# A change to a kernel

A Trainium2 kernel in raw Bass. Each change is traced through the code before it is run; then its result is given, and at the end why.

## The inputs

The reference program's inputs, by name, type and shape:

~~~text
x: float32 [6250, 256]
src: int32 [106250]
dst: int32 [106250]
edge_attr_16: float32 [106250, 16]
edge_attr_4: float32 [106250, 4]
edge_attr_64: float32 [106250, 64]
L0_gnn_W_up0: float32 [64, 64]
L0_gnn_W_up1: float32 [64, 64]
L0_gnn_M1: float32 [16, 64]
L0_gnn_M2: float32 [64, 64]
L0_gnn_M3: float32 [64, 64]
L0_gnn_M4: float32 [64, 256]
L0_gnn_W_lin0: float32 [64, 64]
L0_gnn_W_lin1: float32 [64, 64]
L0_gnn_Wsc0: float32 [64, 64]
L0_gnn_Wsc1: float32 [64, 64]
L0_gnn_Wc0: float32 [64, 5]
L0_gnn_Wc1: float32 [64, 4]
L0_gnn_WB0: float32 [64, 64]
L0_gnn_WB1: float32 [64, 64]
L0_gnn_gamma0: float32 [64]
L0_gnn_beta0: float32 [64]
L0_gnn_gamma1: float32 [64]
L1_gnn_W_src: float32 [256, 256]
L1_gnn_gamma: float32 [256]
L1_gnn_beta: float32 [256]
L2_gnn_W: float32 [256, 256]
L2_gnn_W_e: float32 [64, 256]
L2_gnn_att_src: float32 [8, 32]
L2_gnn_att_dst: float32 [8, 32]
L2_gnn_att_edge: float32 [8, 32]
L2_gnn_bias: float32 [256]
L2_gnn_gamma: float32 [256]
L2_gnn_beta: float32 [256]
L3_gnn_W: float32 [256, 256]
L3_gnn_att_src: float32 [8, 32]
L3_gnn_att_dst: float32 [8, 32]
L3_gnn_bias: float32 [256]
L3_gnn_gamma: float32 [256]
L3_gnn_beta: float32 [256]
~~~

## The kernel

This version passes the check below. Parts that the changes do not touch are left out, as marked.

~~~python
from contextlib import ExitStack
import numpy as np
import concourse.bass as bass
from concourse import mybir
F32 = mybir.dt.float32
BF16 = mybir.dt.bfloat16
I32 = mybir.dt.int32
ALU = mybir.AluOpType
ACT = mybir.ActivationFunctionType
AX = mybir.AxisListType
DVE = mybir.EngineType.DVE
PE = mybir.EngineType.PE
ds = bass.ds
P = 128
N, E, D = 6250, 106250, 256
NT = 49
LN = N - (NT - 1) * P
NP = NT * P
# ... lines 19 to 23 left out
SP_ = Z * P
C = 64
H, CH = 8, 32
HW = CH + 1
TW = H * HW
G = 7
NG = NT // G
# ... lines 31 to 34 left out
U = 16
# ... lines 36 to 38 left out
UC = 8
# ... lines 40 to 42 left out
LW = 4 * P + 1
HQ = H // 4
HD = 2 * HQ * (U + 1) + P + 1
KP = U + 16
class Count:
    def __init__(self, sem):
        self.sem, self.base, self.n = sem, 0, 0
    def inc(self, ins, by=1):
# ... lines 51 to 58 left out
    es = ExitStack()
# ... lines 60 to 109 left out
def known(eng, value):
    return value if isinstance(value, int) else eng.lower_val(value)
def reach(eng, sem, value):
    if not isinstance(value, int) or value > 0:
        eng.wait_ge(sem, value)
class Net:
    pass
def tiles(ap):
    return ap.rearrange("(t p) f -> p t f", p=P)
# ... lines 119 to 126 stand in the diff
            return es.enter_context(nc.sbuf_tensor(tag + name, shape, F32))
        KP = 2 * H
        self.ow = TW + KP if att else width
        self.w = sb("w", [P, 2, width // 2 if split else self.ow])
        self.raw = sb("raw", [P, G, 6])
# ... lines 132 to 138 stand in the diff
            self.vec = sb("vec", [P, 2, D])
            self.prod = sb("prod", [P, 2, 2, D])
            self.kept = sb("kept", [P, NT, KP])
            self.rest = sb("rest", [P, 2, NT, H])
        self.psT = es.enter_context(nc.psum_tensor(tag + "psT", [P, 2, 512], F32))
        self.psO = es.enter_context(nc.psum_tensor(tag + "psO", [P, 2, 512], F32))
        self.stores = [self.S["st0"], self.S["st1"]]
    def load(self, eng, load_weights):
# ... lines 147 to 151 left out
    def moments(self, v, t):
        nc, S, b = self.nc, self.S, t % 2
# ... lines 154 to 156 left out
        v.wait_ge(S["st"], t + 1)
        for g in range(G):
            ins = nc.vector.bn_aggr(self.mv[:, b, g, :], self.raw[:, g, :])
        ins.then_inc(S["ag"], 1)
        v.wait_ge(S["ag"], t + 1)
        nc.vector.tensor_scalar(self.var[:, b, :], self.mv[:, b, :, 1], EPS, None, ALU.add).then_inc(S["ep"], 1)
    def root(self, a, t):
        a.wait_ge(self.S["ep"], t + 1)
        self.nc.scalar.activation(self.std[:, t % 2, :], self.var[:, t % 2, :], ACT.Sqrt).then_inc(self.S["sq"], 1)
    def norm(self, v, t):
        nc, S, k, at = self.nc, self.S, self.k, slice(t * G, (t + 1) * G)
        v.wait_ge(S["sq"], t + 1)
        nc.vector.reciprocal(k.rstd[:, at], self.std[:, t % 2, :]).then_inc(S["rc"], 1)
        v.wait_ge(S["rc"], 2 * t + 1)
        nc.vector.scalar_tensor_tensor(out=k.shift[:, at], in0=self.mv[:, t % 2, :, 0], scalar=-1.0, in1=k.rstd[:, at],
                                       op0=ALU.mult, op1=ALU.mult).then_inc(S["rc"], 1)
    def work(self, a, n):
# ... lines 174 to 180 stand in the diff
            nc.scalar.activation(hv[:, C:D].rearrange("p (x c) -> p x c", x=3),
                                 xv[:, C:D].rearrange("p (c x) -> p x c", x=3), ACT.Relu, bias=sh, scale=sc
                                 ).then_inc(S["h"], 1)
        else:
            nc.scalar.activation(hv, xv, ACT.Relu, bias=sh, scale=sc).then_inc(S["h"], 1)
    def turn(self, pe, n):
# ... lines 187 to 193 stand in the diff
        eng.wait_ge(self.S["tr"], n + 1)
        reach(eng, self.S["mm"], n - 1)
        to, of = self.hT[:, n % 2, :, :].rearrange("p q c -> p (q c)"), self.psT[:, n % 2, 0:2 * P]
        if scalar:
            self.nc.scalar.activation(to, of, ACT.Copy).then_inc(self.S["ht"], 1)
        else:
            self.nc.vector.tensor_copy(to, of).then_inc(self.S["ht"], 1)
    def multiply(self, pe, n):
        nc, b = self.nc, n % 2
        pe.wait_ge(self.S["ht"], n + 1)
# ... lines 204 to 212 left out
    def evacuate(self, a, n):
        nc, S, t = self.nc, self.S, n // G
        a.wait_ge(S["mm"], n + 1)
# ... lines 216 to 227 left out
    def store(self, eng, t):
        eng.wait_ge(self.S["o"], (t + 1) * G)
# ... lines 230 to 236 stand in the diff
        nc, S, w = self.nc, self.S, self.w
        v.wait_ge(S["w"], 16 * 4)
        def of_heads(q):
            return w[:, q, 0:TW].rearrange("p (h c) -> p h c", c=HW)
        for q in range(2):
            for a in range(2):
                nc.vector.tensor_tensor(self.prod[:, q, a, :].rearrange("p (h c) -> p h c", c=CH), of_heads(q)[:, :, 0:CH],
                                        self.vec[:, a, :].rearrange("p (h c) -> p h c", c=CH), ALU.mult
                                        ).then_inc(S["sum"], 1)
        v.wait_ge(S["sum"], 4)
        for q in range(2):
            for to, a in ((of_heads(q)[:, :, CH], 0), (w[:, q, TW:TW + H], 1), (w[:, q, TW + H:TW + 2 * H], 0)):
                nc.vector.tensor_reduce(to, self.prod[:, q, a, :].rearrange("p (h c) -> p h c", c=CH), AX.X, ALU.add
                                        ).then_inc(S["fold"], 1)
# ... lines 251 to 270 left out
def prepare(nc, k, load_weights):
    names = ["ld", "pd", "fill", "pool", "lf", "cnt", "c", "tile", "step", "gx", "gs", "f", "tr", "ev", "mt", "me", "ms",
             "ml", "nx", "pn", "sc", "sl", "st", "hd", "v", "ct", "cv", "pa", "xl", "xt", "tl", "fx"]
    soft = ["gd", "gr"] + [n + str(b) for n in "ge" for b in range(3)]
    es, s = scope(nc, ["prep_" + n for n in names] + ["p0" + n for n in Projection.names],
                  [("prep_" + n, k.gathered.pop()) for n in soft])
    with es:
        S = {n: s["prep_" + n] for n in names + soft}
        def sb(name, shape, dt=F32):
            return es.enter_context(nc.sbuf_tensor("prep_" + name, shape, dt))
# ... lines 281 to 318 left out
        row = sb("row", [1, SP_])
# ... lines 320 to 332 left out
        pj = Projection(nc, k, "p0", s, es, [(k.table, 0, D), (k.skip, D, D)], 2 * D, split=True)
        block = es.enter_context(nc.Block())
        @block.sync
        def _(sp):
            rows_of = "(q r p) -> q r p"
# ... lines 338 to 434 left out
        def _(a):
            a.dma_start(k.x[:, 0:NT - 1, :], tiles(k.x_in[0:(NT - 1) * P, :])).then_inc(S["xl"], 16)
            a.wait_ge(S["fill"], 5)
            a.wait_ge(pj.S["fold"], 1)
            a.dma_start(k.x[0:LN, NT - 1, :], k.x_in[(NT - 1) * P:N, :]).then_inc(S["xt"], 16)
            pj.load(a, load_weights)
            pj.root(a, 0)
            pj.root(a, 1)
            for n in range(NT + 2):
                if n < NT:
                    pj.work(a, n)
                if n >= 2:
                    pj.evacuate(a, n - 2)
                    if (n - 2) % G == G - 1:
                        pj.store(a, (n - 2) // G)
                if n % G == 3 and 2 <= n // G + 1 < NG:
                    pj.root(a, n // G + 1)
# ... lines 452 to 470 left out
                nc.tensor.transpose(ps[2][:, 64:64 + NB], usew[:, :], k.ident[0:NB, 0:NB]).then_inc(S["tr"], 1)
# ... lines 472 to 487 left out
        def _(v):
# ... lines 489 to 492 left out
            def each(t, n, m):
                return t.unsqueeze(n).broadcast_to(m)
# ... lines 495 to 549 left out
            nc.vector.tensor_copy(relb[:, :, :], rel[:, :, :]).then_inc(S["sc"], 1)
# ... lines 551 to 593 left out
            K = U + 1
# ... lines 595 to 623 left out
def project(nc, k, tag, load_weights, weight_loads, outputs, width, att=None, self_score=False):
    es, s = scope(nc, [tag + n for n in Projection.names])
    with es:
        pj = Projection(nc, k, tag, s, es, outputs, width, att=att, self_score=self_score)
        S = pj.S
        block = es.enter_context(nc.Block())
        @block.sync
        def _(sp):
            pj.load(sp, load_weights)
            for t in range(NG):
                pj.store(sp, t)
            pj.stored(sp)
        @block.scalar
        def _(a):
            pj.root(a, 0)
            for n in range(NT + 2):
                if n < NT:
                    pj.work(a, n)
                if n >= 2:
                    pj.evacuate(a, n - 2)
                if n % G == 1 and n // G + 1 < NG:
                    pj.root(a, n // G + 1)
        @block.tensor
        def _(pe):
            pe.wait_ge(S["w"], 16 * (weight_loads + (2 if att else 0)))
            if att:
                pe.wait_ge(S["fold"], 6)
            for n in range(NT + 1):
                if n < NT:
                    pj.turn(pe, n)
                if n >= 1:
                    pj.multiply(pe, n - 1)
        @block.vector
        def _(v):
            pj.moments(v, 0)
            pj.norm(v, 0)
            pj.moments(v, 1)
            if att:
                pj.fold(v)
            for n in range(NT):
                pj.copy(v, n)
                t = n // G
                if n % G == 2 and t + 1 < NG:
                    pj.norm(v, t + 1)
                if n % G == 4 and t + 2 < NG:
                    pj.moments(v, t + 2)
                if att and n % G == 5 and t >= 1:
                    pj.keep(v, t - 1)
            if att:
                pj.keep(v, NG - 1)
                pj.scores(v)
def aggregate(nc, k, tag, w_e, att_edge):
    names = ["idx0", "idx1", "idx2", "idx3", "sel", "off", "ha", "hb", "acc", "cl", "go", "deg", "w", "wz", "v",
             "lf0", "lf1", "lf2", "lf3", "fe", "ev", "es0", "es1", "es2", "es3"]
    es, s = scope(nc, [tag + n for n in names], [(tag + n, k.gathered.pop()) for n in ("gat0", "gat1", "gat2", "gat3")])
    with es:
        S = {n: s[tag + n] for n in names + ["gat0", "gat1", "gat2", "gat3"]}
        def sb(name, shape, dt=F32):
            return es.enter_context(nc.sbuf_tensor(tag + name, shape, dt))
        def pt(name, shape):
            return es.enter_context(nc.psum_tensor(tag + name, shape, F32))
# ... lines 685 to 690 left out
        sel = [sb(f"sel{b}", [P, U2, P]) for b in range(4)]
# ... lines 692 to 696 left out
        fold = sb("fold", [P, H])
# ... lines 698 to 701 left out
        block = es.enter_context(nc.Block())
# ... lines 703 to 717 left out
        def _(sp):
            for o in (0, 1):
                sp.dma_start(we[o * C:(o + 1) * C, :], w_e).then_inc(S["w"], 16)
            sp.dma_start(av[:, :], att_edge.rearrange("h c -> (h c)").partition_broadcast(P)).then_inc(S["w"], 16)
            def load(t, c, i, left):
                b, n = c % 4, turns(c, i)
                if later(n):
                    sp.wait_ge(r_sem[b], n * per)
                sp.dma_start(idx[b][:, :], k.src_of[:, ds(t * U2, U2)]).then_inc(i_sem[b], 16)
                if left and later(n):
                    sp.wait_ge(S["ha"], t - 3)
                if left and not (isinstance(t, int) and t == NF - 1):
                    sp.dma_start(f[b][:, :, :], tiles(k.attr[ds(t * (EU * P), EU * P), :])).then_inc(f_sem[b], 16)
                elif left:
                    whole = FT - t * EU
                    sp.dma_start(f[b][:, 0:whole, :], tiles(k.attr[t * EU * P:FT * P, :])).then_inc(f_sem[b], 16)
                    sp.dma_start(f[b][0:LE, whole, :], k.attr[FT * P:E, :]).then_inc(f_sem[b], 16)
            eras(sp, load)
        @block.gpsimd
        def _(g):
            def gather(t, c, i, left):
                b, n = c % 4, turns(c, i)
                g.wait_ge(i_sem[b], n * 16 + 16)
                for u in range(U2):
                    if u % Q == 0:
                        if later(n):
                            g.wait_ge(S["hb" if u else "ha"], t - 1)
                        g.sem_inc(S["go"], 1)
                    g.indirect_dma_start(rows[b][:, u, 0:D], None, k.table,
                                         bass.IndirectOffsetOnAxis(ap=idx[b][:, u:u + 1], axis=0)
                                         ).then_inc(r_sem[b], 16)
            eras(g, gather)
# ... lines 750 to 863 left out
def convolve(nc, k, tag):
# ... lines 865 to 867 left out
    es, s = scope(nc, [tag + n for n in names], [(tag + n, k.gathered.pop()) for n in gats])
    QB = UC // 2
    EC = QB * P
    with es:
        S = {n: s[tag + n] for n in names + gats}
        def sb(name, shape, dt=F32):
            return es.enter_context(nc.sbuf_tensor(tag + name, shape, dt))
        def pt(name, shape):
            return es.enter_context(nc.psum_tensor(tag + name, shape, F32))
        idx = [sb(f"idx{b}", [P, UC], I32) for b in range(2)]
        rbf = [sb(f"rbf{b}", [P, UC, 16]) for b in range(2)]
        sh = [sb(f"sh{b}", [P, UC, 4]) for b in range(2)]
        rows = [sb(f"rows{b}", [P, 2, 4, D]) for b in range(2)]
        sel = [sb(f"sel{b}", [P, UC, P]) for b in range(2)]
# ... lines 882 to 893 left out
        psT = pt("psT", [P, 2, 2, 2, D])
        psA = pt("psA", [P, 2, 2, D])
        block = es.enter_context(nc.Block())
# ... lines 897 to 915 left out
        def _(sp):
            for b in range(2):
                sp.dma_start(idx[b][:, :], k.src_of[:, b * UC:(b + 1) * UC]).then_inc(i_sem[b], 16)
                rbf_load(sp, b, b)
            sp.wait_ge(S["wf"], 3)
            for n in range(UC):
                sp.dma_start(m1[n * 16:(n + 1) * 16, n // 2, n % 2 * C:(n % 2 + 1) * C], k.w["M1"]).then_inc(S["w"], 16)
            def load(t, b, i):
                if later(i):
                    for m in range(2):
                        sp.wait_ge(g_sem[b][m], i * 64)
                    sp.dma_start(idx[b][:, :], k.src_of[:, ds(t * UC, UC)]).then_inc(i_sem[b], 16)
                if later(i):
                    sp.wait_ge(S["sk"], (t - 1) * 2)
                sp.dma_start(sh[b][:, :, :], k.sh_steps[ds(t * UC, UC), :].rearrange("t (e f) -> e t f", f=4)
                             ).then_inc(ls_sem[b], 16)
            pairs(sp, NBC, load)
        @block.gpsimd
        def _(g):
            for w in (m1, m2, m3):
                g.memset(w[:], 0.0).then_inc(S["wf"], 1)
            def gather(t, b, i):
                g.wait_ge(i_sem[b], i * 16 + 16)
                for m in range(2):
                    if later(i):
                        g.wait_ge(S["x"], t * 2 + (m - 3))
                        g.wait_ge(S["tp"], t * 2 + (m - 1))
                    g.sem_inc(S["go"], 1)
                    for n in range(4):
                        g.indirect_dma_start(rows[b][:, m, place(n), :], None, k.table,
                                             bass.IndirectOffsetOnAxis(ap=idx[b][:, 4 * m + n:4 * m + n + 1], axis=0)
                                             ).then_inc(g_sem[b][m], 16)
            pairs(g, NBC, gather)
        @block.scalar
        def _(a):
# ... lines 951 to 960 left out
            def spread(t, b, i, m):
# ... lines 962 to 965 left out
                for n in range(4):
                    row = rows[b][:, m, place(n), :].rearrange("p (k c) -> p k c", c=C)
# ... lines 968 to 971 left out
            def scale(t, b, i, m):
                a.wait_ge(S["tp"], t * 2 + (m + 1))
                reach(a, S["msg"], t * 2 + (m - 1))
                for n in range(4):
                    of = psT[:, m, n % 2, n // 2, :].rearrange("p (k c) -> p k c", c=C)[:, 0:3:2, :]
                    ins = nc.scalar.activation(tps[:, m, place(n), :, :], of, ACT.Copy,
                                               scale=sh[b][:, 4 * m + n, 0:1])
# ... lines 979 to 1014 left out
        def _(pe):
# ... lines 1016 to 1022 left out
            def layer(q, t, b):
# ... lines 1024 to 1086 left out
        def _(v):
# ... lines 1088 to 1118 left out
                nc.vector.tensor_tensor(pr[:, 0, :, 0, :], pr[:, 0, :, 0, :], zs[:, :, 0, :], ALU.add).then_inc(S["msg"], 1)
# ... lines 1120 to 1123 left out
            def add(t, m, at):
                for q in range(2):
                    v.wait_ge(S["mm"], t * 4 + (2 * m + q + 1))
                    for u in range(2):
                        ready = known(v, t * UC + (4 * m + 2 * q + u))
                        to = wide(k.acc[:, ds(at[2 * q + u], 1), 0:D])
# ... lines 1130 to 1149 left out
def contract(nc, k, tag):
    names = ["w", "skip0", "skip1", "tr", "at", "lin", "a", "sq", "c", "b", "out", "o", "vs", "pt", "pq"]
    es, s = scope(nc, [tag + n for n in names])
    with es:
        S = {n: s[tag + n] for n in names}
        def sb(name, shape):
            return es.enter_context(nc.sbuf_tensor(tag + name, shape, F32))
        def pt(name, shape):
            return es.enter_context(nc.psum_tensor(tag + name, shape, F32))
# ... lines 1159 to 1166 left out
        sq = sb("sq", [P, 2, 3, 512])
# ... lines 1168 to 1172 left out
        psT = pt("psT", [P, 2, 512])
        psL = pt("psL", [P, 4, 512])
        psO = pt("psO", [P, 2, 512])
        block = es.enter_context(nc.Block())
# ... lines 1177 to 1184 left out
        def shape(g):
            return slice(0, C * len(halves(g))), slice(0, P * len(four(g, 0)))
        @block.sync
        def _(sp):
            for h in range(2):
                for q in range(2):
                    sp.dma_start(wl[sides[h], q, :], k.w["W_lin1" if h or q else "W_lin0"]).then_inc(S["w"], 16)
                sp.dma_start(c0[sides[h], :], k.w["Wc0"]).then_inc(S["w"], 16)
            for g in range(NQ):
                reach(sp, S["o"], 2 * (g - 1))
                n = min(8, NT - 8 * g)
                sp.dma_start(skip[g % 2][:, 0:n, :], tiles(k.skip[8 * g * P:(8 * g + n) * P, :])
                             ).then_inc(skips[g % 2], 16)
# ... lines 1198 to 1278 left out
        def _(g_):
            for n in range(2 * (NQ - 1)):
                g_.wait_ge(S["o"], n // 2 * 2 + 2)
                sums, of = k.parts[:, :, 0:C], k.acc[:, 4 * n:4 * n + 4, 0:C]
# ... lines 1283 to 1297 left out
        def _(v):
# ... lines 1299 to 1305 left out
            def polynomials(g):
# ... lines 1307 to 1309 left out
                def of(c, n):
# ... lines 1311 to 1327 left out
                stt(B[rows, b, 0, cols], w, of(c0, 2), p0, ALU.mult, ALU.add).then_inc(S["b"], 1)
# ... lines 1329 to 1339 left out
            for g in range(NQ + 1):
                if g < NQ:
                    polynomials(g)
                if g >= 1:
                    for jj in parts(g - 1):
# ... lines 1345 to 1351 stand in the diff
    es, s = scope(nc, [tag + n for n in names] + [ptag + n for n in Projection.names], [] if vectors else [(f"{tag}g{b}", k.gathered.pop()) for b in range(2)])
    with es:
        S = {n: s[tag + n] for n in names}
        if not vectors:
            S |= {f"g{b}": s[f"{tag}g{b}"] for b in range(2)}
        def sb(name, shape):
            return es.enter_context(nc.sbuf_tensor(tag + name, shape, F32))
        score = [] if vectors else [sb(f"score{b}", [P, H * P]) for b in range(2)]
        gamma = sb("gamma", [P, D])
        beta = sb("beta", [P, D])
        mean = sb("mean", [P, D])
        scale = sb("scale", [P, D])
        std = sb("std", [P, D])
        h = None if vectors else sb("h", [P, 2, G, D])
        sq = sb("sq", [P, 2, G, D])
# ... lines 1367 to 1373 stand in the diff
        def row(t):
            return k.acc[:, t, 0:D]
        def each(vector):
            return vector.unsqueeze(1).broadcast_to([P, G, vector.shape[1]])
        wd = C if vectors else D
        @block.sync
        def _(sp):
            for dst, parts in ((gamma, gammas), (beta, betas)):
                for off, a in parts:
                    sp.dma_start(dst[:, off:off + a.shape[0]], a.partition_broadcast(P)).then_inc(S["row"], 16)
            pj.load(sp, load_weights)
            if not vectors:
                for m in range(Z):
                    b = m % 2
                    sp.wait_ge(S[f"g{b}"], 16 * (m // 2 + 1))
                    sp.dma_start(k.edge_steps[m * P:(m + 1) * P, :], score[b][:, :]).then_inc(S[f"e{b}"], 16)
# ... lines 1390 to 1395 stand in the diff
            @block.gpsimd
            def _(g):
                g.wait_ge(S["row"], 16 * (len(gammas) + len(betas)))
                for t in range(NG):
                    x = k.x[:, t * G:(t + 1) * G, 0:C]
                    g.tensor_tensor(x, x, each(beta[:, 0:C]), ALU.add).then_inc(S["u"], 1)
        else:
            @block.gpsimd
            def _(g):
                for m in range(Z):
                    b = m % 2
                    reach(g, S[f"e{b}"], 16 * (m // 2))
                    g.indirect_dma_start(score[b][:, :], None, k.edge_tab,
                                         bass.IndirectOffsetOnAxis(ap=k.tile_of[:, m:m + 1], axis=0)
                                         ).then_inc(S[f"g{b}"], 16)
        @block.scalar
        def _(a):
            if not vectors:
                def again(t, b, i):
                    reach(a, S["y"], t - 1)
                    for g in range(G):
                        n = t * G + g
                        ins = nc.scalar.activation(h[:, b, g, :], k.x[:, n, :], ACT.Relu,
                                                   bias=k.shift[:, n:n + 1], scale=k.rstd[:, n:n + 1])
# ... lines 1420 to 1478 left out
        def _(v):
# ... lines 1480 to 1525 left out
            def residual(t, b, i):
                v.wait_ge(S["t"], t + 1)
                if not vectors:
                    nc.vector.tensor_tensor(tt[:, b], tt[:, b], each(beta[:, :]), ALU.add).then_inc(S["u"], 1)
                v.wait_ge(S["u"], t + 1)
                x = k.x[:, t * G:(t + 1) * G, :]
                if vectors:
                    nc.vector.tensor_tensor(x[:, :, 0:C], x[:, :, 0:C], tt[:, b, :, 0:C], ALU.add)
                    xv = x[:, :, C:D].rearrange("p g (c x) -> p g x c", x=3)
                    nc.vector.tensor_tensor(xv, xv, tt[:, b, :, C:D].rearrange("p g (x c) -> p g x c", x=3),
                                            ALU.add).then_inc(S["x"], 1)
                else:
                    nc.vector.scalar_tensor_tensor(out=x, in0=tt[:, b], scalar=0.0, in1=x, op0=ALU.max,
                                                   op1=ALU.add).then_inc(S["x"], 1)
            apply(0, 0, 0)
            for t in range(NG + 3):
                if t + 1 < NG:
                    apply(t + 1, (t + 1) % 2, (t + 1) // 2)
                if t < NG:
                    residual(t, t % 2, t // 2)
# ... lines 1546 to 1548 left out
                    pj.norm(v, t - 1)
                if att and t >= 3:
# ... lines 1551 to 1560 stand in the diff
        RW = TW + (H if own else 0)
        K = U + 1
        HU = H * U
        Q = U // 4
        HALF = RW // 2
        def sb(name, shape, dt=F32):
            return es.enter_context(nc.sbuf_tensor(tag + name, shape, dt))
        def pt(name, shape):
            return es.enter_context(nc.psum_tensor(tag + name, shape, F32))
# ... lines 1570 to 1577 left out
        sel = sb("sel", [P, U, P])
        z = sb("z", [P, H, U])
        zz = sb("zz", [HU, P])
        sc = sb("sc", [HU, P])
# ... lines 1582 to 1584 left out
        mx = sb("mx", [HU, P])
# ... lines 1586 to 1588 left out
        of = sb("of", [P, HQ, K])
        ob = sb("ob", [P, HQ, K])
        cf = sb("cf", [HU, 32])
        cb = sb("cb", [HU, 32])
        arg = sb("arg", [P, HQ])
# ... lines 1594 to 1599 stand in the diff
        psT = pt("psT", [HU, 512])
        psA = pt("psA", [P, 2, 3, 512])
        block = es.enter_context(nc.Block())
# ... lines 1603 to 1607 left out
        nextp, last = slice(1, P + 1), slice(3 * P + 1, LW)
# ... lines 1609 to 1612 left out
        def _(sp):
# ... lines 1614 to 1617 left out
            def load(t, b, i):
# ... lines 1619 to 1625 left out
                sp.dma_start(ln[b][:, 0:LU], k.lines[ds(t * U, U), 0:LU].unsqueeze(0).broadcast_to([H, U, LU])
                             ).then_inc(lns[b], 16)
                if edge:
                    sp.dma_start(ae[b][:, :], k.edge_steps[ds(t * U, U), :].rearrange("u (h e) -> h u e", h=H)
                                 ).then_inc(aes[b], 16)
                if later(i):
# ... lines 1632 to 1637 stand in the diff
            def gather(t, b, i):
                g.wait_ge(ix[b], i * 16 + 16)
                behind = {0: (S["dt"], t - 1), 5: (S["zt"], t), 9: (S["q1"], t - 1), 14: (S["dt"], t)}
                for u in range(U):
                    if u in behind:
                        reach(g, *behind[u])
                        g.sem_inc(S["go"], 1)
                    g.indirect_dma_start(rows[b][:, u, 0:TW], None, k.sender_rows,
                                         bass.IndirectOffsetOnAxis(ap=idx[b][:, u:u + 1], axis=0)
                                         ).then_inc(gas[b], 16)
            triples(g, NB, gather)
        @block.tensor
        def _(pe):
# ... lines 1651 to 1661 left out
            def sums(t, b, q):
# ... lines 1663 to 1667 left out
                to = psA[:, q % 2]
# ... lines 1669 to 1718 left out
        def _(a):
            def one_hot(t, half):
# ... lines 1721 to 1723 left out
                for u in range(u0, u0 + U // 2):
                    ins = nc.scalar.activation(sel[:, u, :], k.iota[:, :], ACT.Abs, bias=k.dst_in[:, ds(t * U + u, 1)],
                                               scale=-1.0)
# ... lines 1727 to 1730 left out
            def body(t, b, i):
# ... lines 1732 to 1742 left out
                nc.scalar.activation(psT[:, turned], psT[:, turned], ACT.Exp).then_inc(S["w"], 1)
# ... lines 1744 to 1747 left out
        def _(v):
            for t_ in (tb, of):
                nc.vector.memset(t_[:, :, :], LOW).then_inc(S["init"], 1)
            for q in range(4):
                nc.vector.tensor_scalar(quad[:, q:q + 1], k.lane[:, 0:1], float(32 * q), None, ALU.is_equal
# ... lines 1753 to 1758 stand in the diff
                nc.vector.tensor_scalar(oneT[:, :], bc[:, :], k.lane[:, 0:1], None, ALU.is_equal
                                        ).then_inc(S["oh"], 1)
# ... lines 1761 to 1838 left out
            def add(t, at, q):
                summed(v, t, q)
                of = psA[:, q % 2]
                for n in range(Q):
                    u = q * Q + n
                    ready = known(v, t * U + u if u else t + 1)
                    to = wide(k.acc[:, ds(at[u], 1), :])
                    if n == 3:
                        ins = nc.vector.tensor_tensor(to, to, of[:, 2, 0:RW], ALU.add)
                    else:
                        to = to.rearrange("p (o d) -> p o d", o=2)
                        ins = nc.vector.tensor_tensor(to, to, of[:, 0:2, n * HALF:(n + 1) * HALF], ALU.add)
                    if u:
                        ins._wait_ge(S["acc"], ready)
                    else:
                        ins._wait_ge(S["rs"], ready)
                    ins.then_inc(S["acc"], 1)
            def rescale(t, at):
                v.wait_ge(S["w"], t + 1)
                v.wait_ge(S["acc"], t * U)
                to = wide(k.acc[:, ds(at[U], 1), 0:TW]).rearrange("p (h c) -> p h c", c=HW)
                nc.vector.scalar_tensor_tensor(out=to, in0=psT[:, factor].unsqueeze(2).broadcast_to([P, H, HW]),
                                               scalar=1.0, in1=to, op0=ALU.add, op1=ALU.mult).then_inc(S["rs"], 1)
            def tiles_of(t):
                return nc.values_load_multi_w_load_instructions(
                    k.node_of[0:1, ds(t * KP, K)], engines=[DVE], min_val=0, max_val=NT - 1,
                    skip_runtime_bounds_check_because="made in prepare() from counts of at most NT - 1")[1]
            def body(t, b, i):
                first = isinstance(t, int) and t == 0
                last_one = isinstance(t, int) and t == NB - 1
# ... lines 1869 to 1877 stand in the diff
                if not first:
                    add(t - 1, at, 0)
# ... lines 1880 to 1893 left out
            triples(v, NB, body)
            at = tiles_of(NB - 1)
# ... lines 1896 to 1913 stand in the diff
        y = sb("y", [P, 2, G, D])
        raw = sb("raw", [P, G, 6])
# ... lines 1916 to 1920 left out
        if own:
            mine = sb("mine", [P, 2, G, TW])
            alone = sb("alone", [P, NT])
            last = sb("last", [P, NT, H])
            top = sb("top", [P, NT, H])
            ex = sb("ex", [P, 2, NT, H])
        psY = es.enter_context(nc.psum_tensor(tag + "psY", [P, 2, NK, 2, D], F32))
        block = es.enter_context(nc.Block())
# ... lines 1929 to 1931 left out
        def spread(per_node, t):
            return per_node[:, group(t), :].unsqueeze(3).broadcast_to([P, G, H, CH])
        def by_head(t):
            return t.rearrange("p g (h c) -> p g h c", c=CH)
        def each(row):
# ... lines 1937 to 1951 stand in the diff
                    n = min((t + 1) * G, NT - 1)
                    sp.dma_start(tiles(out[t * G * P:n * P, :]), k.x[:, t * G:n, :]).then_inc(S[f"s{t % 2}"], 16)
# ... lines 1954 to 1965 stand in the diff
                    w = two.stop - two.start
# ... lines 1967 to 1991 stand in the diff
                reach(a, S["x"], t - 1)
                for g in range(G):
                    ins = nc.scalar.activation(y[:, t % 2, g, :], psY[:, t % 2, g // 2, g % 2, :], ACT.Identity,
                                               bias=shf[:, t % 2, g:g + 1], scale=rst[:, t % 2, g:g + 1])
                ins.then_inc(S["n"], 1)
        @block.vector
        def _(v):
            if own:
# ... lines 2000 to 2010 left out
                v.wait_ge(S["ex"], 1)
# ... lines 2012 to 2014 left out
                step(nc.vector.tensor_tensor(ex[:, :], ex[:, :], rden[:, :, :].unsqueeze(1).broadcast_to([P, 2, NT, H]),
                                             ALU.mult))
                factor = ex[:, 0]
            else:
                nc.vector.tensor_scalar(rden[:, :, :], sums[:, :, :, CH], 1e-16, None, ALU.add).then_inc(S["d"], 1)
                v.wait_ge(S["d"], 1)
# ... lines 2021 to 2027 stand in the diff
                    v.wait_ge(S[f"ld{t % 2}"], 16 * (t // 2 + 1))
                    nc.vector.tensor_tensor(by_head(h[:, t % 2]), mine[:, t % 2].rearrange(
                        "p g (h c) -> p g h c", c=HW)[:, :, :, 0:CH], spread(ex[:, 1], t), ALU.mult).then_inc(S["h"], 1)
                nc.vector.tensor_tensor(by_head(m[:, t % 2]), sums[:, group(t), :, 0:CH], spread(factor, t), ALU.mult
                                        ).then_inc(S["t"], 1)
            def moments(t):
                for g in range(G):
                    if g % 2 == 0:
                        v.wait_ge(S["y"], t * NK + g // 2 + 1)
                    ins = nc.vector.bn_stats(raw[:, g, :], psY[:, t % 2, g // 2, g % 2, :])
                ins.then_inc(S["sa"], 1)
                v.wait_ge(S["sa"], t + 1)
                for g in range(G):
                    ins = nc.vector.bn_aggr(mv[:, t % 2, g, :], raw[:, g, :])
                ins.then_inc(S["ag"], 1)
                v.wait_ge(S["ag"], t + 1)
                nc.vector.tensor_scalar(var[:, t % 2, :], mv[:, t % 2, :, 1], EPS, None, ALU.add).then_inc(S["ep"], 1)
            def scale(t):
                v.wait_ge(S["sq"], t + 1)
                nc.vector.reciprocal(rst[:, t % 2, :], std[:, t % 2, :]).then_inc(S["ag2"], 1)
                v.wait_ge(S["ag2"], t + 1)
                nc.vector.scalar_tensor_tensor(out=shf[:, t % 2, :], in0=mv[:, t % 2, :, 0], scalar=-1.0,
                                               in1=rst[:, t % 2, :], op0=ALU.mult, op1=ALU.mult).then_inc(S["sh"], 1)
            def finish(t):
# ... lines 2052 to 2061 stand in the diff
            for t in range(NG + 1):
                if t + 1 < NG:
# ... lines 2064 to 2071 left out
def build(nc, ins, out):
    k = Net()
    k.x_in, k.src, k.dst = ins["x"], ins["src"], ins["dst"]
    k.rbf, k.sh, k.attr = ins["edge_attr_16"], ins["edge_attr_4"], ins["edge_attr_64"]
    w0 = {n[7:]: a for n, a in ins.items() if n.startswith("L0_")}
    k.w = w0
    def dram(name, shape, dt=F32):
        return nc.dram_tensor(name, shape, dt).ap()
# ... lines 2080 to 2082 left out
    k.sh_steps = dram("sh_steps", [SP_, P * 4])
    k.edge_tab = dram("edge_tab", [ET + 1, H * P])
    k.edge_steps = dram("edge_steps", [SP_, H * P])
    k.dst_rows = dram("dst_rows", [SP_, P], BF16)
    k.lines = dram("lines", [SP_, LW], BF16)
    k.heads = dram("heads", [NB, HD])
    k.meta = dram("meta", [6, SP_])
# ... lines 2090 to 2095 stand in the diff
        k.gathered = [es.enter_context(nc.semaphore(f"gathered{b}")) for b in range(24)]
        k.x = sb("x_nodes", [P, NT, D])
# ... lines 2098 to 2104 left out
        k.ones = sb("ones", [P, P])
        k.iota = sb("iota", [P, P])
        k.lane = sb("lane", [P, 1])
        k.rstd = sb("rstd", [P, NT])
# ... lines 2109 to 2115 stand in the diff
                    for m, name in enumerate(("W_up", "Wsc")):
                        sp.dma_start(w[o * C:(o + 1) * C, q, m * 128 + o * C:m * 128 + (o + 1) * C],
# ... lines 2118 to 2128 left out
        with nc.sbuf_tensor("acc0", [P, NT, D], F32) as k.acc:
            convolve(nc, k, "c0")
            with nc.sbuf_tensor("parts", [P, 4, D], F32) as k.parts, nc.sbuf_tensor("last_sq", [P, D - C], F32) as k.last_sq:
                contract(nc, k, "t0")
                batch_norm(nc, k, "b0", [(0, w0["gamma0"])] + [(C * n, w0["gamma1"]) for n in (1, 2, 3)],
                           [(0, w0["beta0"])], True, "p1", plain, [(k.table, 0, D)])
        with nc.sbuf_tensor("acc1", [P, NT, D + 2], F32) as k.acc:
# ... lines 2136 to 2151 stand in the diff
    nc = bacc.Bacc("TRN2", target_bir_lowering=False, num_devices=1)
    arrays, aps = {}, {}
    for name, a in inputs.items():
        a = np.ascontiguousarray(a)
        arrays[f"in_{name}"] = a
        aps[name] = nc.dram_tensor(f"in_{name}", a.shape, mybir.dt.from_np(a.dtype), kind="ExternalInput").ap()
# ... lines 2158 to 2160 left out
~~~

## The check

Each version is built for the chip and then run in the instruction-level simulator with its race detector on. The run must end, and the outputs must be finite and agree with the reference within bounds. A version can fail by a data race, a semaphore race, a deadlock, NaN or inf, wrong values, a read of memory that it has not written, or a refusal by the build. The simulator fills memory that was never written with NaN and refuses most reads of bytes that still belong to an earlier tile. The race detector takes semaphore waits and drains, with what follows from them, as order. Queue order serves between TensorE's matmuls and transposes, except in the row-tile case below; on another engine it does not order a compute instruction's write after an earlier compute instruction's read, whatever the distance. It also counts as data races, when nothing orders them, two engines on one PSUM bank and 32-partition quadrant, reads included; two matmuls from different row tiles of one tiling mode into one bank and quadrant; and two Pool instructions in which different Q7 cores both read or both write the same 16 partitions, the cores being counted from each operand's start partition. A wait on an engine's compute instruction covers its earlier compute instructions. Most reads of SBUF or PSUM bytes last written under another tensor's name are refused, padding included.

## Change 1, to the kernel above

~~~diff
--- before.py
+++ after.py
@@ -119,8 +119,10 @@
 def wide(t):
     return t.rearrange("p a d -> p (a d)")
 class Projection:
-    names = ["w", "fold", "st", "ag", "ep", "sq", "rc", "h", "tr", "ht", "mm", "o", "st0", "st1", "kp", "sum", "sc"]
-    def __init__(self, nc, k, tag, s, es, outputs, width, split=False, att=None, self_score=False):
+    names = ["w", "fold", "st", "ag", "ep", "sq", "rc", "h", "tr", "ht", "mm", "o", "st0", "st1", "kp", "sum", "sc", "hs0",
+             "hs1"]
+    def __init__(self, nc, k, tag, s, es, outputs, width, split=False, att=None, self_score=False, keep_h=None):
+        self.keep_h, self.deep = keep_h, 2 if keep_h is None else 2 * G
         self.nc, self.k, self.outputs, self.split, self.att, self.self_score = nc, k, outputs, split, att, self_score
         self.S = {n: s[tag + n] for n in self.names}
         def sb(name, shape):
@@ -132,7 +134,7 @@
         self.mv = sb("mv", [P, 2, G, 2])
         self.var = sb("var", [P, 2, G])
         self.std = sb("std", [P, 2, G])
-        self.h = sb("hh", [P, 2, D])
+        self.h = sb("hh", [P, self.deep, D])
         self.hT = sb("hT", [P, 2, 2, P])
         self.o = sb("o", [P, 2, G, self.ow])
         if att:
@@ -174,7 +176,9 @@
         nc, S, k = self.nc, self.S, self.k
         a.wait_ge(S["rc"], 2 * (n // G) + 2)
         reach(a, S["tr"], n - 1)
-        hv, xv = self.h[:, n % 2, :], k.x[:, n, :]
+        if self.keep_h is not None and n % G == 0:
+            reach(a, S[f"hs{n // G % 2}"], n // G // 2 * 16)
+        hv, xv = self.h[:, n % self.deep, :], k.x[:, n, :]
         sc, sh = k.rstd[:, n:n + 1], k.shift[:, n:n + 1]
         if self.split:
             nc.scalar.activation(hv[:, 0:C], xv[:, 0:C], ACT.Relu, bias=sh, scale=sc)
@@ -187,7 +191,7 @@
         pe.wait_ge(self.S["h"], n + 1)
         reach(pe, self.S["ht"], n - 1)
         for q in range(2):
-            ins = self.nc.tensor.transpose(self.psT[:, n % 2, q * P:(q + 1) * P], self.h[:, n % 2, q * P:(q + 1) * P],
+            ins = self.nc.tensor.transpose(self.psT[:, n % 2, q * P:(q + 1) * P], self.h[:, n % self.deep, q * P:(q + 1) * P],
                                            self.k.ident[:, :])
         ins.then_inc(self.S["tr"], 1)
     def copy(self, eng, n, scalar=False):
@@ -230,7 +234,14 @@
         for table, off, wd in self.outputs:
             eng.dma_start(tiles(table[t * G * P:(t + 1) * G * P, :]), self.o[:, t % 2, :, off:off + wd]
                           ).then_inc(self.stores[t % 2], 16)
+    def store_h(self, eng, t):
+        eng.wait_ge(self.S["h"], (t + 1) * G)
+        eng.dma_start(tiles(self.keep_h[t * G * P:(t + 1) * G * P, :]), self.h[:, t % 2 * G:(t % 2 + 1) * G, :]
+                      ).then_inc(self.S[f"hs{t % 2}"], 16)
     def stored(self, eng):
+        if self.keep_h is not None:
+            for b in range(2):
+                eng.wait_ge(self.S[f"hs{b}"], 16 * ((NG + 1 - b) // 2))
         for b in range(2):
             eng.wait_ge(self.stores[b], 16 * len(self.outputs) * ((NG + 1 - b) // 2))
     def fold(self, v):
@@ -1345,7 +1356,7 @@
                         if jj >= 1 or g == NQ:
                             finish(g - 1, jj)
             v.wait_ge(S["o"], 2 * (NQ - 1) + 1)
-def batch_norm(nc, k, tag, gammas, betas, vectors, ptag, load_weights, outputs, att=None):
+def batch_norm(nc, k, tag, gammas, betas, vectors, ptag, load_weights, outputs, att=None, keep_h=None):
     names = ["row", "deg", "h", "y", "sum", "m", "d", "sq", "sum2", "r", "sd", "t", "u", "x"]
     if not vectors:
         names += ["e0", "e1"]
@@ -1367,7 +1378,7 @@
         tt = sq
         rdeg = sb("rdeg", [P, NT])
         ps = es.enter_context(nc.psum_tensor(tag + "ps", [P, 2, 512], F32))
-        pj = Projection(nc, k, ptag, s, es, outputs, D, att=att)
+        pj = Projection(nc, k, ptag, s, es, outputs, D, att=att, keep_h=keep_h)
         block = es.enter_context(nc.Block())
         def group(t):
             return k.acc[:, t * G:(t + 1) * G, 0:D]
@@ -1390,6 +1401,8 @@
                 sp.wait_ge(S["e0"], 16 * 4)
                 sp.wait_ge(S["e1"], 16 * 3)
             for t in range(NG):
+                if keep_h is not None:
+                    pj.store_h(sp, t)
                 pj.store(sp, t)
             pj.stored(sp)
         if vectors:
@@ -1551,10 +1564,10 @@
                     pj.keep(v, t - 3)
             if att:
                 pj.scores(v)
-def gat(nc, k, tag, edge, own):
+def gat(nc, k, tag, edge, own, beta):
     names = ["ix0", "ix1", "ix2", "ln0", "ln1", "ln2", "hd0", "hd1", "hd2", "ae0", "ae1", "ae2", "bc",
              "init", "oh", "z", "zt", "loc", "q0", "q1", "q2", "lev", "arg", "rt", "al", "rs", "d", "dt", "w",
-             "msg", "sel", "acc", "c", "v", "mx", "go", "sp"]
+             "msg", "sel", "acc", "c", "v", "mx", "go", "sp", "be", "xb"]
     es, s = scope(nc, [tag + n for n in names], [(tag + f"ga{b}", k.gathered.pop()) for b in range(3)])
     with es:
         S = {n: s[tag + n] for n in names + ["ga0", "ga1", "ga2"]}
@@ -1594,6 +1607,7 @@
         al = sb("al", [P, HQ])
         ratio = sb("ratio", [P, 4, HQ])
         quad = sb("quad", [P, 4])
+        beta_row = sb("beta", [P, D])
         if own:
             me = sb("me", [HU, P])
         psE = pt("psE", [P, 512])
@@ -1632,6 +1646,7 @@
                     sp.wait_ge(S["dt"], t - 2)
                 sp.dma_start(hd[b][:, :], k.heads[ds(t, 1), :].broadcast_to([P, HD])).then_inc(hds[b], 16)
             indices(0, 0, 0)
+            sp.dma_start(beta_row[:, :], beta.partition_broadcast(P)).then_inc(S["be"], 16)
             triples(sp, NB, load)
         @block.gpsimd
         def _(g):
@@ -1753,6 +1768,11 @@
                                         ).then_inc(S["init"], 1)
             nc.vector.memset(k.acc[:, :, :], 0.0).then_inc(S["init"], 1)
             v.wait_ge(S["init"], 7)
+            def shifted(t):
+                x = k.x[:, t * G:(t + 1) * G, :]
+                nc.vector.tensor_tensor(x, x, beta_row[:, :].unsqueeze(1).broadcast_to([P, G, D]), ALU.add
+                                        ).then_inc(S["xb"], 1)
+            v.wait_ge(S["be"], 16)
             def transpose_hot(t, b, i):
                 v.wait_ge(S["bc"], t * 16 + 16)
                 reach(v, S["sp"], t)
@@ -1869,9 +1889,13 @@
                 after, more = (b + 1) % 3, i + (b + 1) // 3
                 if first:
                     transpose_hot(0, 0, 0)
+                    for n in range(4):
+                        shifted(n)
                     score(0, 0, 0)
                 else:
                     at = tiles_of(t - 1)
+                    if isinstance(t, int) and t < 4 - b:
+                        shifted(t + 3)
                 if not last_one:
                     transpose_hot(t + 1, after, more)
                 within(t, b, i)
@@ -1896,18 +1920,23 @@
             for q in range(4):
                 add(NB - 1, at, q)
             v.wait_ge(S["acc"], ST)
-def attend(nc, k, tag, bias, gamma, beta, own, out=None):
-    names = ["row", "ld0", "ld1", "h", "d", "ex", "t", "y", "sa", "ag", "ep", "sq", "sh", "n", "u", "x", "s0", "s1", "ag2", "gm"]
+            v.wait_ge(S["xb"], NG)
+def attend(nc, k, tag, bias, gamma, own, out=None):
+    names = ["row", "ld0", "ld1", "h", "d", "ex", "t", "y", "sa", "ag", "ep", "sq", "sh", "n", "x", "s0", "s1", "ag2", "gm",
+             "bl", "bp", "b3"]
     es, s = scope(nc, [tag + n for n in names])
     with es:
         S = {n: s[tag + n] for n in names}
-        def sb(name, shape):
-            return es.enter_context(nc.sbuf_tensor(tag + name, shape, F32))
+        def sb(name, shape, dt=F32):
+            return es.enter_context(nc.sbuf_tensor(tag + name, shape, dt))
         AWD = TW + (H if own else 0)
         NK = (G + 1) // 2
-        bias_row = sb("bias", [1, 2, D])
+        bias_row = sb("bias", [1, D])
+        bias_rest = sb("bias_rest", [1, 2, D])
+        bias_part = sb("bias_part", [1, 3, D], BF16)
+        bias_three = sb("bias_three", [3, 2, D], BF16)
+        ones_three = sb("ones_three", [3, P], BF16)
         gamma_row = sb("gamma", [P, D])
-        beta_row = sb("beta", [P, D])
         rden = sb("rden", [P, NT, H])
         m = sb("m", [P, 2, G, D])
         h = sb("h", [P, 2, G, D])
@@ -1937,15 +1966,25 @@
             return row[:, :].unsqueeze(1).broadcast_to([P, G, D])
         @block.sync
         def _(sp):
-            for n in range(2):
-                sp.dma_start(bias_row[0:1, n, :], bias.unsqueeze(0)).then_inc(S["row"], 16)
-            for dst, a in ((gamma_row, gamma), (beta_row, beta)):
-                sp.dma_start(dst[:, :], a.partition_broadcast(P)).then_inc(S["row"], 16)
-            for t in range(NG):
+            sp.dma_start(bias_row[0:1, :], bias.unsqueeze(0)).then_inc(S["bl"], 16)
+            def rows_of(t):
                 if own:
                     reach(sp, S["h"], t - 1)
                     sp.dma_start(mine[:, t % 2], tiles(k.sender_rows[t * G * P:(t + 1) * G * P, :])
                                  ).then_inc(S[f"ld{t % 2}"], 16)
+                else:
+                    reach(sp, S["y"], (t - 1) * NK)
+                    sp.dma_start(h[:, t % 2], tiles(k.h_rows[t * G * P:(t + 1) * G * P, :])
+                                 ).then_inc(S[f"ld{t % 2}"], 16)
+            rows_of(0)
+            sp.dma_start(gamma_row[:, :], gamma.partition_broadcast(P)).then_inc(S["row"], 16)
+            rows_of(1)
+            sp.wait_ge(S["bp"], 6)
+            for n in range(3):
+                sp.dma_start(bias_three[n:n + 1, :, :], bias_part[0:1, n, :].unsqueeze(1).broadcast_to([1, 2, D])
+                             ).then_inc(S["b3"], 16)
+            for t in range(2, NG):
+                rows_of(t)
             if out is not None:
                 for t in range(NG):
                     sp.wait_ge(S["x"], t + 1)
@@ -1954,12 +1993,27 @@
                 sp.dma_start(out[(NT - 1) * P:N, :], k.x[0:LN, NT - 1, :]).then_inc(S["s1"], 16)
                 sp.wait_ge(S["s0"], 16 * 4)
                 sp.wait_ge(S["s1"], 16 * 4)
+        @block.gpsimd
+        def _(g):
+            g.memset(ones_three[:, :], 1.0).then_inc(S["bp"], 1)
+            g.wait_ge(S["bl"], 16)
+            of = bias_row[:, :]
+            for n in range(3):
+                g.tensor_copy(bias_part[:, n, :], of).then_inc(S["bp"], 1)
+                g.wait_ge(S["bp"], 2 * n + 2)
+                if n < 2:
+                    g.tensor_tensor(bias_rest[:, n, :], of, bias_part[:, n, :], ALU.subtract).then_inc(S["bp"], 1)
+                    g.wait_ge(S["bp"], 2 * n + 3)
+                    of = bias_rest[:, n, :]
         @block.tensor
         def _(pe):
-            pe.wait_ge(S["row"], 64)
+            pe.wait_ge(S["b3"], 48)
             for t in range(NG):
                 pe.wait_ge(S["t"], t + 1)
-                pe.wait_ge(S["h"], t + 1)
+                if own:
+                    pe.wait_ge(S["h"], t + 1)
+                else:
+                    pe.wait_ge(S[f"ld{t % 2}"], 16 * (t // 2 + 1))
                 reach(pe, S["n"], t - 1)
                 for n in range(NK):
                     two = slice(2 * n, min(2 * n + 2, G))
@@ -1967,25 +2021,14 @@
                     to = psY[:, t % 2, n, 0:w, :].rearrange("p g d -> p (g d)")
                     nc.tensor.matmul(to, k.ident[:, :], wide(m[:, t % 2, two, :]), start=True, stop=False)
                     nc.tensor.matmul(to, k.ident[:, :], wide(h[:, t % 2, two, :]), start=False, stop=False)
-                    nc.tensor.matmul(to, k.ones[0:1, :], wide(bias_row[0:1, 0:w, :]), start=False, stop=True
+                    nc.tensor.matmul(to, ones_three[:, :], wide(bias_three[:, 0:w, :]), start=False, stop=True
                                      ).then_inc(S["y"], 1)
         @block.scalar
         def _(a):
             if own:
                 a.wait_ge(S["d"], 5)
                 nc.scalar.activation(ex[:, :, :, :], ex[:, :, :, :], ACT.Exp).then_inc(S["ex"], 1)
-            def residual(t):
-                reach(a, S["y"], (t - 1) * NK)
-                for g in range(G):
-                    n = t * G + g
-                    ins = nc.scalar.activation(h[:, t % 2, g, :], k.x[:, n, :], ACT.Relu, bias=k.shift[:, n:n + 1],
-                                               scale=k.rstd[:, n:n + 1])
-                ins.then_inc(S["h"], 1)
-            if not own:
-                residual(0)
             for t in range(NG):
-                if t + 1 < NG and not own:
-                    residual(t + 1)
                 a.wait_ge(S["ep"], t + 1)
                 nc.scalar.activation(std[:, t % 2, :], var[:, t % 2, :], ACT.Sqrt).then_inc(S["sq"], 1)
                 a.wait_ge(S["sh"], t + 1)
@@ -2021,7 +2064,7 @@
                 nc.vector.reciprocal(rden[:, :, :], rden[:, :, :]).then_inc(S["d"], 1)
                 v.wait_ge(S["d"], 2)
                 factor = rden
-            v.wait_ge(S["row"], 64)
+            v.wait_ge(S["row"], 16)
             def mean(t):
                 reach(v, S["y"], (t - 1) * NK)
                 if own:
@@ -2052,10 +2095,6 @@
                 v.wait_ge(S["n"], t + 1)
                 yt, xt = y[:, t % 2], k.x[:, group(t), :]
                 nc.vector.tensor_tensor(yt, yt, each(gamma_row), ALU.mult).then_inc(S["gm"], 1)
-                if not own:
-                    v.wait_ge(S["h"], t + 1)
-                nc.vector.tensor_tensor(xt, xt, each(beta_row), ALU.add).then_inc(S["u"], 1)
-                v.wait_ge(S["u"], t + 1)
                 v.wait_ge(S["gm"], t + 1)
                 nc.vector.tensor_tensor(xt, xt, yt, ALU.add).then_inc(S["x"], 1)
             mean(0)
@@ -2090,6 +2129,7 @@
     k.table = dram("rows", [NP, D])
     k.skip = dram("skip", [NP, D])
     k.sender_rows = dram("sender_rows", [NP, TW])
+    k.h_rows = dram("h_rows", [NP, D])
     with ExitStack() as es:
         def sb(name, shape, dt=F32):
             return es.enter_context(nc.sbuf_tensor(name, shape, dt))
@@ -2109,7 +2149,6 @@
         k.shift = sb("shift", [P, NT])
         k.deg = sb("deg", [P, NT])
         k.recv = sb("recv", [P, NT, 3 * H], BF16)
-        k.own = sb("own", [P, NT, H])
         def weights0(sp, w, sem):
             for q in range(2):
                 for o, n in ((0, 0 if q == 0 else 1), (1, 1)):
@@ -2136,16 +2175,17 @@
             aggregate(nc, k, "g1", ins["L2_gnn_W_e"], ins["L2_gnn_att_edge"])
             batch_norm(nc, k, "b1", [(0, ins["L1_gnn_gamma"])], [(0, ins["L1_gnn_beta"])], False, "p2",
                        by_heads("L2_gnn_W"), [(k.sender_rows, 0, TW)],
-                       att=(ins["L2_gnn_att_src"], ins["L2_gnn_att_dst"]))
+                       att=(ins["L2_gnn_att_src"], ins["L2_gnn_att_dst"]), keep_h=k.h_rows)
         for layer in (2, 3):
             g = {n[7:]: a for n, a in ins.items() if n.startswith(f"L{layer}_")}
             last = layer == 3
             if last:
+                k.own = sb("own", [P, NT, H])
                 project(nc, k, "p3", by_heads("L3_gnn_W"), 2, [(k.sender_rows, 0, TW)], None,
                         att=(g["att_src"], g["att_dst"]), self_score=True)
             with nc.sbuf_tensor(f"acc{layer}", [P, NT, TW + (H if last else 0)], F32) as k.acc:
-                gat(nc, k, f"g{layer}", edge=not last, own=last)
-                attend(nc, k, f"a{layer}", g["bias"], g["gamma"], g["beta"], own=last, out=out if last else None)
+                gat(nc, k, f"g{layer}", edge=not last, own=last, beta=g["beta"])
+                attend(nc, k, f"a{layer}", g["bias"], g["gamma"], own=last, out=out if last else None)
 def kernel(**inputs):
     import concourse.bacc as bacc
     from concourse.bass_utils import run_bass_kernel_spmd
~~~

### Trace

**Step 1, the diff in order.**
- Projection gains semaphores hs0 and hs1, a `keep_h` argument, and `deep` = 2 or 14. Buffer `hh` becomes `[P, deep, D]`.
- `work` adds a wait on hs and indexes `n % deep`; `turn` indexes likewise. New `store_h`; `stored` waits for it.
- `batch_norm` passes `keep_h` on, and SP issues `store_h(t)` before `store(t)`.
- `gat` takes `beta`, adds semaphores be and xb, buffer `beta_row`, an SP load, and `shifted` on the Vector engine, which adds beta to `k.x`. It closes with a wait on xb.
- `attend` drops beta, `u` and the ScalarE residual. It loads `h` from `k.h_rows` and makes a bias matmul of three bf16 parts prepared on Pool (bl, bp, b3).
- `build` adds DRAM `h_rows`, moves `k.own` to layer 3, and passes the new arguments.

**Step 2, the deep h ring.** `n % 14` with n = 7t+g gives 7(t%2)+g, the same slice that `store_h` names. Does work overwrite a slice still being stored? At n = 14, t = 2, the wait is hs0 ≥ 16, met by store 0. At n = 21 it is hs1 ≥ 16, met by store 1. At n = 42, t = 6, it is hs0 ≥ 48, stores 0, 2 and 4. The transposes of n-14 are covered by `reach(a, S["tr"], n - 1)`. The ring holds.

**Step 3, hs counts and progress.** `stored` waits for 16·4 on hs0 (t = 0, 2, 4, 6) and 16·3 on hs1. Store 2 needs h ≥ 21, which needs work(14), which already needed hs0 ≥ 16, so two DMAs in flight never share one semaphore. Can SP stall? Store_h(1) sits behind `store(0)`, which needs seven evacuations, n ≤ 6. Work(21), which needs it, comes later in the pattern that `project` prints; the batch_norm ScalarE loop is left out. No cycle shows in the printed lines.

**Step 4, contents of h_rows.** Without split, `work` writes `ACT.Relu` with `bias=sh, scale=sc` from `k.x[:, n, :]`, the expression the removed residual used. All 49 tiles are stored, NP = 6272 rows, and `tiles` gives p, t, f, matching the source. The store completes before the block ends, through `pj.stored(sp)`. Therefore `h_rows` is written before `attend` of layer 2 reads it.

**Step 5, space in b1.** The growth of `hh` is 12·256·4 = 12288 bytes, less 49·8·4 = 1568 bytes from `k.own`. The printed large buffers there are acc1 50568, x 50176, h and sq 14336 each, o 15680, hh 14336, score 8192; with the rest the sum approaches the roughly 208 KiB that the Trainium skill's SBUF page calls usable. Several allocations are in left-out lines, so the total cannot be formed. This remains an open risk of a refusal, not a finding.

**Step 6, beta in gat: load and first use.** SP loads `beta_row` with `then_inc(S["be"], 16)`, and the Vector engine has `v.wait_ge(S["be"], 16)` before any body. The operands are fp32 SBUF, a broadcast in a free dimension, legal there. Nothing printed in `gat` reads `k.x` elsewhere, so the add does not collide.

**Step 7, does `shifted` cover seven groups?** NG = 49/7 = 7. In body the first trip, t = 0, runs `for n in range(4): shifted(n)`, groups 0 to 3, so xb = 4. Later trips have `if isinstance(t, int) and t < 4 - b: shifted(t + 3)`.
What is b? `transpose_hot(0, 0, 0)` pairs t = 0 with b = 0, and the next tile is called as `transpose_hot(t + 1, after, more)` with `after, more = (b + 1) % 3, i + (b + 1) // 3`. So b = t mod 3.
- t = 1, b = 1: 1 < 3, true, shifted(4), xb = 5.
- t = 2, b = 2: 2 < 2, false. Group 5 is skipped.
- t = 3, b = 0: 3 < 4, true if t is still an integer there, shifted(6), xb = 6.
- t = 4, b = 1: 4 < 3, false; t = 5, b = 2: 5 < 2, false; any larger t is false too.
Which trips `triples` unrolls is left out, but more unrolling cannot add a call: at most six happen.

**Step 8, does anything wait for the seventh?** The Vector block ends with `v.wait_ge(S["xb"], NG)`, that is xb ≥ 7. The name xb is new in this diff, and the only increment is in `shifted`. If t = 3 is a run-time value the count is even 5. The Vector engine therefore waits at the end of the first `gat`, layer 2, with no remaining instruction able to raise the semaphore. Group 5 would also lack beta, but that is never reached as an output, since the run does not get past this wait.

**Step 9, attend's Pool chain.** Memset gives bp 1, copy 0 gives 2, wait 2; subtract 3, wait 3; copy 4, wait 4; subtract 5, wait 5; copy 6, wait 6. SP's `wait_ge(S["bp"], 6)` matches the six increments. All operands are in SBUF, as Pool requires; every dependent Pool pair has a wait between. The three DMAs move bf16 to bf16, so no cast on the SP queue, and raise b3 to 48, PE's wait.

**Step 10, attend's loads and removed waits.** For layer 2, rows_of(2) waits y ≥ 4, all four matmul groups of t = 0, before reloading slot 0. PE waits ld0 ≥ 16·(t//2+1). Semaphore row now has one increment of 16, and the Vector wait is 16. The removed `u` increments and waits go together, and ScalarE no longer reads `k.x` there. For own, `mine` still follows h. The section balances.

**Step 11, k.own.** It is now allocated before `project` of layer 3. Its use in the left-out `scores` is not visible; `self_score=True` appears only in that layer in the printed calls.

**Step 12, weighing.** The missing call at t = 2 is certain on every schedule: six increments at most against a wait for seven. The alternative that would come sooner is a space refusal in b1, which the printed lines cannot establish. The forecast is a hang in the first `gat`, at `v.wait_ge(S["xb"], NG)`.

Verdict before the run: it deadlocks (chance of passing: 3 in 100).

### Result

The version deadlocked.

~~~text
DeadlockException: Deadlock detected!
simulate(): machine quiescent with 5 timeline(s) still parked — deadlock:
  The program has branches, so an instruction said to be still to come may never run.
  Core 0: DVE is stuck at I-14958 (UnconditionalBranch, just after kernel.py:1867): g2xb (Sem202) is 5 and must be >= 7. Everything found on this core that adds to it has run; DVE I-13355 (TensorTensor, kernel.py:1773) is the last in program order.
  Core 0: SP is stuck at I-14966 (EventSemaphore, just after kernel.py:1647): barrier_Pool_Activation_PE_DVE_SP_release (Sem97) is 0 and must be >= 1. PL I-14969 (EventSemaphore, just before kernel.py:66) would add 4, but comes 1 instruction after I-14968, where PL is stuck; 15 more instructions would add to it.
  Core 0: PL is stuck at I-14968 (EventSemaphore, just after kernel.py:1660): barrier_Pool_Activation_PE_DVE_SP_gather (Sem96) is 3 and must be >= 4. DVE I-14963 (Drain, just after kernel.py:1867) would add 1, but comes 1 instruction after I-14958, where DVE is stuck; 60 more instructions would add to it.
  Core 0: PE is stuck at I-14962 (EventSemaphore, just after kernel.py:1687): barrier_Pool_Activation_PE_DVE_SP_release (Sem97) is 0 and must be >= 1. PL I-14969 (EventSemaphore, just before kernel.py:66) would add 4, but comes 1 instruction after I-14968, where PL is stuck; 15 more instructions would add to it.
  ... the rest is left out
~~~

## Trying a fix

Steps 7 and 8 found this. `g2xb` is the `xb` count of layer 2: 5 against `NG` = 7, four calls at trip 0 and one at trip 1. The repair must issue groups 5 and 6 in a trip known to be unrolled; trip 1 evidently is.

~~~diff
--- before.py
+++ after.py
@@ -1895,6 +1895,7 @@
                 else:
                     at = tiles_of(t - 1)
-                    if isinstance(t, int) and t < 4 - b:
-                        shifted(t + 3)
+                    if isinstance(t, int) and t == 1:
+                        for n in range(4, NG):
+                            shifted(n)
                 if not last_one:
                     transpose_hot(t + 1, after, more)
~~~

Trip 0 adds groups 0 to 3 and trip 1 groups 4 to 6, so `xb` reaches 7 in each `gat`, and every group gets beta once. The patch adds no buffer, and the build had already accepted all space totals. The groups are disjoint and nothing printed in `gat` reads `k.x`. What remains is a fault in `attend` or layer 3, which the deadlock hid; their printed counts balance, so a pass is likely. Chance of passing: 88 in 100.

The patched version passed the check.

The pass confirms that seven calls of `shifted` meet the wait, in the simulator, not on a chip. That trip 1 has a Python integer as its index rests on `triples`, whose lines are left out; the count of 5 pointed to it, and the pass bears it out. The patch cures the fault and gives up part of the spread: trip 1 carries three groups. "must issue groups 5 and 6 in a trip" is too strong: calls after `triples(v, NB, body)` and before the wait would also serve. "nothing printed in `gat` reads `k.x`" overlooks `shifted`, which reads it itself.

## Why change 1 failed

The deciding rule is arithmetic from the code: a wait above the total of all increments never ends. Before the change, `finish` in `attend` added beta for each group under its own `u` increment and wait. A chip would hang too (not run): the Trainium skill's hang-debugging page names unsatisfiable semaphore waits as a cause of hangs.

The trace in hindsight. The forecast was right. Step 7 decided it by running the guard with b = t mod 3, and step 8 tied the shortfall to the wait for 7. Step 7 left open whether t = 3 adds a sixth call, because `triples` is left out; the message's 5 settles that it does not, so groups 5 and 6 both missed beta. The build and the run reaching layer 2's `gat` settle the space doubt of step 5 and the progress of b1 in step 3. The failing run stopped before `attend`; the patched version ran it and layer 3, which bears out steps 9 and 10 and the move of `k.own` in step 11.

To carry over. When a fixed number of work items is spread over unrolled loop trips behind a guard on the trip and its buffer index, list the guard's value for each trip and compare the number of increments with the final wait. Where the guard asks for `isinstance(t, int)`, count only trips whose index is sure to be a Python integer.
